# A change to a kernel

A Trainium2 kernel in Tile for eight cores. Each change is traced through the code before it is run; then its result is given, and at the end why.

## The inputs

From the reference program:

~~~python
kernel_name = 'mk_vit_tower_cls_d1_tok_img1024_r4_a092cb'
~~~

The reference program's inputs, by name, type and shape, before any split over the cores:

~~~text
x: bfloat16 [16, 3, 96, 96]
cls_tok: bfloat16 [1, 1, 256]
L0_tok_W: bfloat16 [256, 768]
L0_tok_b: bfloat16 [256]
L0_tok_cls_token: bfloat16 [1, 1, 256]
L0_tok_pos_embed: bfloat16 [1, 37, 256]
L0_attn_w_q: bfloat16 [16, 256, 64]
L0_attn_w_k: bfloat16 [16, 256, 64]
L0_attn_w_v: bfloat16 [16, 256, 64]
L0_attn_w_o: bfloat16 [1024, 256]
L0_ffn_Wr: bfloat16 [256, 8]
L0_ffn_br: bfloat16 [8]
L0_ffn_W1: bfloat16 [8, 256, 1024]
L0_ffn_b1: bfloat16 [8, 1024]
L0_ffn_W2: bfloat16 [8, 1024, 256]
L0_ffn_b2: bfloat16 [8, 256]
~~~

## The kernel

This version passes the check below. Lines that stand in the diff are not repeated here, as marked.

~~~python
import numpy as np
# ... lines 2 to 7 stand in the diff
ACTF = mybir.ActivationFunctionType
AX = mybir.AxisListType
NT = 76
GROUPS = [list(range(8))]
def input_shard_spec():
    return {
        "x": (("core_a", "core_b", "hbm"), None, None, None),
        "L0_ffn_W1": ("hbm", None, None),
        "L0_ffn_W2": ("hbm", None, None),
        "L0_ffn_b1": ("hbm", None),
        "L0_ffn_b2": ("hbm", None),
    }
def _tables():
    ident = np.eye(128, dtype=np.float32)
    ups = np.triu(np.ones((128, 128), np.float32), 1)
    sel = np.zeros((128, NT), np.float32)
    for b in range(2):
        for t in range(38):
            c = b * 38 + t
            if t == 0:
                sel[39, c] = 1.0
            elif t == 1:
                sel[0, c] = 1.0
                sel[38, c] = 1.0
            else:
                sel[t - 1, c] = 1.0
                sel[37, c] = 1.0
    cst = np.concatenate([ident, ups, sel], 1).astype(ml_dtypes.bfloat16)
# ... lines 36 to 347 stand in the diff
~~~

## The check

Each version is built for the chip and then run in the instruction-level simulator with its race detector on. The run must end, and the outputs must be finite and agree with the reference within bounds. A version can fail by a data race, a semaphore race, a deadlock, NaN or inf, wrong values, a read of memory that it has not written, or a refusal by the build. The simulator fills memory that was never written with NaN and refuses most reads of bytes that still belong to an earlier tile. Tile gives a tile its slot at its first write; tiles of one tag take their slots in the order in which the code first writes them, while other ready work may be reordered; a deadlock over slots is found when the kernel is built.

## Change 1, to the kernel above

~~~diff
--- before.py
+++ after.py
@@ -2,6 +2,8 @@
 import ml_dtypes
 import concourse.bass as bass
 from concourse import mybir
+from concourse.engine_type import EngineType
+from concourse.libnrt import PhysicalAddress, get_dma_mask_from_physical, logical_to_physical_core_id
 BF = mybir.dt.bfloat16
 F32 = mybir.dt.float32
 ALU = mybir.AluOpType
@@ -36,312 +38,378 @@
     blk = np.zeros((8, 8 * NT), np.float32)
     for hc in range(8):
         blk[hc, hc * NT:(hc + 1) * NT] = 1.0
-    mt = np.zeros((8, 128, 34), np.float32)
+    par = np.zeros((8, 128, 2 * NT + 10), np.float32)
     for r in range(8):
+        par[r, :, 0:NT] = r % 2
+        par[r, :, NT:2 * NT] = 1 - r % 2
         for c in range(8):
-            mt[r, :, c] = c < r
-            mt[r, :, 8 + c] = c < (r ^ 1)
-            mt[r, :, 16 + c] = c == r
-            mt[r, :, 24 + c] = c == (r ^ 1)
-        mt[r, :, 32] = r % 2 == 0
-        mt[r, :, 33] = r % 2 == 1
-    return cst, blk.astype(ml_dtypes.bfloat16), mt.reshape(8 * 128, 34)
+            par[r, :, 2 * NT + c] = c < 2 * (r // 2)
+        par[r, :, 2 * NT + 8] = 1 - r % 2
+        par[r, :, 2 * NT + 9] = r % 2
+    return cst, blk.astype(ml_dtypes.bfloat16), par.reshape(8 * 128, 2 * NT + 10).astype(ml_dtypes.bfloat16)
+def _phys(arm, r):
+    return logical_to_physical_core_id(arm.logical - arm.logical % 8 + r, arm.node_id_4)
+def _engines(arm, s, d):
+    return get_dma_mask_from_physical(_phys(arm, s), _phys(arm, d))
+def _send(cc, arm, r, dst, src, sem):
+    pa = PhysicalAddress.from_phys(_phys(arm, r))
+    cc.remote_dma(dst, src, remote_sem=sem, pid=pa.pnc, routing_id=pa.rid,
+                  dma_engine_mask=_engines(arm, arm.logical % 8, r))
 def kernel(tc, ins, outs):
     nc = tc.nc
-    pid = nc.partition_id()
-    cst_np, blk_np, mt_np = _tables()
+    pid = nc.gpsimd.partition_id()
+    cst_np, blk_np, par_np = _tables()
     cst_d = nc.inline_tensor(cst_np, name="cst_tab")
     blk_d = nc.inline_tensor(blk_np, name="blk_tab")
-    mt_d = nc.inline_tensor(mt_np, name="mask_tab")
+    par_d = nc.inline_tensor(par_np, name="par_tab")
     x, W = ins["x"], ins["L0_tok_W"]
     W1, W2 = ins["L0_ffn_W1"], ins["L0_ffn_W2"]
+    V_, S_, G_, T_ = nc.vector, nc.scalar, nc.gpsimd, nc.tensor
+    POOL = [mybir.EngineType.Pool]
     with tc.sbuf_pool(name="sb", bufs=1) as P, tc.sbuf_pool(name="wk", bufs=2) as WK, \
-            tc.psum_pool(name="pa", bufs=3) as PA, tc.psum_pool(name="pb", bufs=2) as PB:
-        nc.scalar.preload_act_table_set("natural_log_exp_and_others")
-        x48 = P.tile([128, 2 + NT * 16], BF, name="x48")
-        nc.gpsimd.memset(x48[:], 0.0)
+            tc.psum_pool(name="pa", bufs=3) as PA, tc.psum_pool(name="pb", bufs=2) as PB, \
+            tc.manual_schedule():
+        S_.preload_act_table_set("natural_log_exp_and_others")
+        wpad = P.tile([128, 512], BF, name="wpad")
+        V_.memset(wpad[:], 0.0)
+        x96 = P.tile([96, 1232], BF, name="x96")
+        V_.memset(x96[:, 0:1216].rearrange("p (b f) -> p b f", b=2)[:, :, 0:40], 0.0)
+        V_.memset(x96[:, 1216:1232], 0.0)
+        ones = P.tile([128, 128], BF, name="ones")
+        V_.memset(ones[:], 1.0)
+        eps = P.tile([128, 1], F32, name="eps")
+        V_.memset(eps[:], 1e-5)
+        Wsb = P.tile([128, 2, 768], BF, name="Wsb")
         cst = P.tile([128, 256 + NT], BF, name="cst")
-        nc.scalar.dma_start(out=cst[:], in_=cst_d[:, :])
+        nc.sync.dma_start(out=Wsb[:, 0], in_=W[0:128, :])
+        S_.dma_start(out=cst[:], in_=cst_d[:, :])
+        nc.sync.dma_start(out=Wsb[:, 1], in_=W[128:256, :])
         ident = cst[:, 0:128]
         ups = cst[:, 128:256]
         sel0 = cst[:, 256:256 + NT]
-        k = 0
-        for s_ in range(2):
-            for b in range(2):
-                for c in range(3):
-                    o = x48[s_ * 64 + c * 16:s_ * 64 + c * 16 + 16, 1 - s_ + (b * 38 + 2) * 16:1 - s_ + (b * 38 + 38) * 16]
-                    (nc.sync, nc.scalar)[k % 2].dma_start(
-                        out=o.rearrange("p (i w) -> p i w", w=96),
-                        in_=x[b, c].rearrange("(i p) w -> p i w", p=16))
-                    k += 1
-        Wsb = P.tile([128, 2, 768], BF, name="Wsb")
-        nc.sync.dma_start(out=Wsb[:], in_=W.rearrange("(a e) d -> e a d", a=2))
+        def load_x(eng, s_, b, c):
+            lo = 8 - 8 * s_ + (b * 38 + 2) * 16
+            o = x96[32 * c + s_:32 * c + 32:2, lo:lo + 576]
+            eng.dma_start(out=o.rearrange("p (i w) -> p i w", w=96), in_=x[b, c].rearrange("(i p) w -> p i w", p=16))
         ptab = P.tile([40, 256], BF, name="ptab")
-        nc.scalar.dma_start(out=ptab[0:37], in_=ins["L0_tok_pos_embed"][0])
-        nc.scalar.dma_start(out=ptab[37:38], in_=ins["L0_tok_b"][:].unsqueeze(0))
-        nc.scalar.dma_start(out=ptab[38:39], in_=ins["L0_tok_cls_token"][0])
-        nc.scalar.dma_start(out=ptab[39:40], in_=ins["cls_tok"][0])
-        wq, wk, wv = [], [], []
+        for k in range(2):
+            load_x(S_, 0, 0, k)
+            load_x(nc.sync, 1, 0, k)
+        load_x(S_, 0, 0, 2)
+        load_x(G_, 1, 0, 2)
+        for k in range(3):
+            load_x(G_, 0, 1, k)
+            load_x(G_, 1, 1, k)
+        G_.dma_start(out=ptab[0:37], in_=ins["L0_tok_pos_embed"][0])
+        G_.dma_start(out=ptab[37:38], in_=ins["L0_tok_b"][:].unsqueeze(0))
+        G_.dma_start(out=ptab[38:39], in_=ins["L0_tok_cls_token"][0])
+        G_.dma_start(out=ptab[39:40], in_=ins["cls_tok"][0])
         qkv = []
         for nm in ("q", "k", "v"):
-            if nm == "v":
-                t = P.tile([128, 16, 2, 64], BF, name="w" + nm)
-                nc.sync.dma_start(out=t[:], in_=ins["L0_attn_w_" + nm].rearrange("h (p j) k -> p h j k", j=2))
-            else:
-                t = P.tile([128, 2, 1024], BF, name="w" + nm)
-                for j in range(2):
-                    nc.sync.dma_start(out=t[:, j].rearrange("p (h k) -> p h k", k=64),
-                                      in_=ins["L0_attn_w_" + nm].rearrange("h (p j) k -> j p h k", j=2)[j])
+            t = P.tile([128, 8, 4, 64], BF, name="w" + nm)
+            src = ins["L0_attn_w_" + nm].rearrange("(i x) (p j) k -> x p i (j k)", x=2, j=4)
+            for xx in range(2):
+                nc.sync.dma_start(out=t[xx * 64:xx * 64 + 64].rearrange("p i j k -> p i (j k)"), in_=src[xx])
             qkv.append(t)
         wq, wk, wv = qkv
         wo = P.tile([128, 8, 256], BF, name="wo")
         nc.sync.dma_start(out=wo[:], in_=ins["L0_attn_w_o"].rearrange("(i p) d -> p i d", p=128))
+        yT4 = P.tile([128, 4, 2, 64], BF, name="yT4")
+        G_.memset(yT4[:], 0.0)
+        QT = P.tile([128, 8, 2, 64], BF, name="QT")
+        G_.memset(QT[:], 0.0)
+        pes = []
+        for ch in range(2):
+            pe = P.tile([128, 4, 2, 64], BF, name=f"pe{ch}")
+            G_.memset(pe[:], 0.0)
+            pes.append(pe)
         Wr = P.tile([128, 2, 8], BF, name="Wr")
-        nc.scalar.dma_start(out=Wr[:], in_=ins["L0_ffn_Wr"].rearrange("(j p) e -> p j e", j=2))
+        G_.dma_start(out=Wr[:], in_=ins["L0_ffn_Wr"].rearrange("(j p) e -> p j e", j=2))
         br = P.tile([1, 8], BF, name="br")
-        nc.scalar.dma_start(out=br[:], in_=ins["L0_ffn_br"][:].unsqueeze(0))
-        mt = P.tile([128, 34], F32, name="mt")
-        nc.gpsimd.dma_start(out=mt[:], in_=mt_d[bass.ds(pid * 128, 128), :])
-        blk = P.tile([8, 8 * NT], BF, name="blk")
-        nc.gpsimd.dma_start(out=blk[:], in_=blk_d[:, :])
-        b1 = P.tile([8, 4, 128], BF, name="b1")
-        nc.gpsimd.dma_start(out=b1[:], in_=ins["L0_ffn_b1"].rearrange("e (c p) -> c e p", p=128))
-        b2 = P.tile([1, 4, 256], BF, name="b2")
-        nc.gpsimd.dma_start(out=b2[:], in_=ins["L0_ffn_b2"][:].unsqueeze(0))
+        G_.dma_start(out=br[:], in_=ins["L0_ffn_br"][:].unsqueeze(0))
+        par = P.tile([128, 2 * NT + 10], BF, name="par")
+        G_.dma_start(out=par[:], in_=par_d[bass.ds(pid * 128, 128), :])
+        blk = P.tile([64, 4 * NT], BF, name="blk")
+        b1 = P.tile([64, 4, 128], BF, name="b1")
+        for c in range(2):
+            G_.dma_start(out=blk[32 * c:32 * c + 4], in_=blk_d[4 * c:4 * c + 4, c * 4 * NT:(c + 1) * 4 * NT])
+            G_.dma_start(out=b1[32 * c:32 * c + 4],
+                         in_=ins["L0_ffn_b1"].rearrange("e (c q p) -> c q e p", c=2, p=128)[c])
+        b2 = P.tile([8, 2, 256], BF, name="b2")
+        G_.memset(b2[:], 0.0)
+        for g in range(2):
+            G_.dma_start(out=b2[4 * g:4 * g + 4, g], in_=ins["L0_ffn_b2"][:])
+        parf = P.tile([128, 10], F32, name="parf")
+        G_.tensor_copy(parf[:], par[:, 2 * NT:2 * NT + 10])
         w1s, w2s = [], []
         for e in range(4):
             w1 = P.tile([128, 2, 1024], BF, name=f"w1_{e}")
             nc.sync.dma_start(out=w1[:], in_=W1[e].rearrange("(j p) h -> p j h", j=2))
+            w1s.append(w1)
+        for e in range(4):
             w2 = P.tile([128, 8, 256], BF, name=f"w2_{e}")
             nc.sync.dma_start(out=w2[:], in_=W2[e].rearrange("(c p) d -> p c d", p=128))
-            w1s.append(w1)
             w2s.append(w2)
-        ones = P.tile([128, 128], BF, name="ones")
-        nc.vector.memset(ones[:], 1.0)
-        WT = P.tile([128, 8, 256], BF, name="WT")
-        nc.vector.memset(WT[:], 0.0)
-        for q in range(4):
-            ps = PA.tile([128, 2, 2, 128], BF, name="a2", tag="a2")
-            for m2 in range(2):
-                for a in range(2):
-                    for s_ in range(2):
-                        pw = 2 * (2 * q + m2) + s_
-                        nc.tensor.transpose(ps[s_ * 64:s_ * 64 + 48, m2, a], Wsb[:, a, pw::16], ident)
-            for s_ in range(2):
-                r = slice(s_ * 64, s_ * 64 + 48)
-                (nc.vector.tensor_copy if q % 2 == 0 else nc.scalar.copy)(
-                    WT[r, 2 * q:2 * q + 2].rearrange("p k e -> p (k e)"), ps[r].rearrange("p k a e -> p (k a e)"))
-        hps = PB.tile([128, 512], F32, name="hps", tag="b1")
-        nc.tensor.matmul(hps[:NT, :256], sel0[:40], ptab[:], start=True, stop=False)
-        for m in range(8):
-            nc.tensor.matmul(hps[:NT, :256], x48[:112, 1 + 2 * m:1 + 2 * m + 16 * (NT - 1) + 1:16], WT[:112, m],
-                             start=False, stop=(m == 7))
-        eps = P.tile([128, 1], F32, name="eps")
-        nc.vector.memset(eps[:], 1e-5)
-        def layernorm(src, dst_list, nm):
-            st = P.tile([128, 6], F32, name="st" + nm)
-            nc.vector.bn_stats(st[:NT], src)
-            ag = P.tile([128, 2], F32, name="ag" + nm)
-            nc.vector.bn_aggr(ag[:NT], st[:NT])
-            rs = P.tile([128, 1], F32, name="rs" + nm)
-            nc.scalar.activation(rs[:NT], ag[:NT, 1:2], ACTF.Ln, bias=eps[:NT])
-            nc.scalar.activation(rs[:NT], rs[:NT], ACTF.Exp, scale=-0.5)
-            for d in dst_list:
-                nc.vector.tensor_scalar(d, src, ag[:NT, 0:1], rs[:NT], ALU.subtract, ALU.mult)
-        h0 = P.tile([128, 256], F32, name="h0")
-        nc.scalar.copy(h0[:NT], hps[:NT, :256])
-        ybf = P.tile([128, 256], BF, name="ybf")
-        y32 = P.tile([128, 256], F32, name="y32")
-        layernorm(hps[:NT, :256], [ybf[:NT], y32[:NT]], "1")
-        hy = P.tile([128, 256], F32, name="hy")
-        nc.gpsimd.tensor_add(hy[:NT], h0[:NT], y32[:NT])
-        yps = PB.tile([128, 2, NT], BF, name="yps", tag="b1")
-        for j in range(2):
-            nc.tensor.transpose(yps[:, j], ybf[:NT, j::2], ident[:NT, :NT])
-        yT = P.tile([128, 2, 2, 64], BF, name="yT")
-        nc.gpsimd.memset(yT[:], 0.0)
-        nc.vector.tensor_copy(yT[:, :, :, 0:38], yps[:].rearrange("p j (b t) -> p j b t", b=2))
-        QT = P.tile([128, 8, 2, 38], BF, name="QT")
-        KT = P.tile([128, 8, 2, 38], BF, name="KT")
-        for wt, dst, eng in ((wq, QT, "v"), (wk, KT, "s")):
-            ps = PA.tile([128, 2, 512], F32, name="a2q", tag="a2")
-            for i in range(8):
-                for j in range(2):
-                    nc.tensor.matmul(
-                        ps[:, i // 4, (i % 4) * NT:(i % 4) * NT + NT],
-                        wt[:, j, i * 128:(i + 1) * 128], yT[:, j, :, 0:38], start=(j == 0), stop=(j == 1))
-            o = dst[:].rearrange("p (c i) b t -> p c (i b t)", c=2)
-            if eng == "v":
-                nc.vector.tensor_copy(o, ps[:, :, 0:304])
-            else:
-                nc.scalar.copy(o, ps[:, :, 0:304])
-        V = P.tile([128, 1024], BF, name="V")
-        psv = PA.tile([128, 2, 512], F32, name="a2v", tag="a2")
-        for n in range(2):
+        yp = P.tile([128, 2, NT], BF, name="yp")
+        rp = P.tile([128, 16], BF, name="rp")
+        rall = P.tile([128, 8, 16], BF, name="rall")
+        pin = P.tile([128, 2, NT], BF, name="pin")
+        fin = P.tile([128, 8, 256], BF, name="fin")
+        rt = P.tile([128, 16], BF, name="rt")
+        G_.memset(rt[:], 0.0)
+        G_.memset(fin[:], 0.0)
+        with tc.collective(replica_groups=GROUPS, shared_outs=[yp[:], rp[:], rall[:], pin[:], fin[:]], sems=5) as cc:
+            s_y, s_rp, s_ra, s_pin, s_fin = cc.sems
+            junk = PB.tile([128, 512], F32, name="junk", tag="b1")
+            def warm(n):
+                for _ in range(n):
+                    T_.matmul(junk[:], wpad[:, 0:128], wpad[:], start=True, stop=True)
+            warm(8)
+            WT = P.tile([96, 8, 256], BF, name="WT")
+            k = 0
+            for a in range(2):
+                for mh in range(2):
+                    ps = PA.tile([96, 4, 128], BF, name="a2", tag="a2")
+                    for m in range(4):
+                        T_.transpose(ps[:, m], Wsb[:, a, 4 * mh + m::8], ident)
+                    (V_.tensor_copy if k % 2 == 0 else S_.copy)(WT[:, 4 * mh:4 * mh + 4, a * 128:a * 128 + 128], ps[:])
+                    k += 1
+            hps = PB.tile([128, 512], F32, name="hps", tag="b1")
+            for a in range(2):
+                sl = slice(a * 128, a * 128 + 128)
+                for m in range(8):
+                    T_.matmul(hps[:NT, sl], x96[:, 8 + m:8 + m + 16 * (NT - 1) + 1:16], WT[:, m, sl],
+                              start=(m == 0), stop=False)
+                T_.matmul(hps[:NT, sl], sel0[:40], ptab[:, sl], start=False, stop=True)
+            def ln_stats(src, nm):
+                st = P.tile([128, 6], F32, name="st" + nm)
+                V_.bn_stats(st[:NT], src)
+                ag = P.tile([128, 2], F32, name="ag" + nm)
+                V_.bn_aggr(ag[:NT], st[:NT])
+                rs = P.tile([128, 1], F32, name="rs" + nm)
+                S_.activation(rs[:NT], ag[:NT, 1:2], ACTF.Ln, bias=eps[:NT])
+                S_.activation(rs[:NT], rs[:NT], ACTF.Exp, scale=-0.5)
+                return ag, rs
+            ybf = P.tile([128, 256], BF, name="ybf")
+            ag, rs = ln_stats(hps[:NT, :256], "1")
+            V_.tensor_scalar(ybf[:NT], hps[:NT, :256], ag[:NT, 0:1], rs[:NT], ALU.subtract, ALU.mult)
+            r1 = P.tile([128, 2], F32, name="r1")
+            V_.tensor_scalar(r1[:NT, 0:1], rs[:NT], 1.0, None, ALU.add)
+            V_.tensor_tensor(r1[:NT, 1:2], rs[:NT], ag[:NT, 0:1], ALU.mult)
+            warm(5)
+            yps = PB.tile([128, 4, NT], BF, name="yps", tag="b1")
+            for j in range(4):
+                for xx in range(2):
+                    T_.transpose(yps[xx * 64:xx * 64 + 64, j], ybf[:NT, j::4], ident[:NT, :NT])
+            V_.tensor_copy(yT4[:, :, :, 0:38], yps[:].rearrange("p j (b t) -> p j b t", b=2))
+            hy = P.tile([128, 256], F32, name="hy")
+            V_.tensor_scalar(hy[:NT], hps[:NT, :256], r1[:NT, 0:1], r1[:NT, 1:2], ALU.mult, ALU.subtract)
+            KT = P.tile([128, 8, 2, 38], BF, name="KT")
+            for wt, dst in ((wq, QT), (wk, KT)):
+                ps = PA.tile([128, 2, 512], F32, name="a2q", tag="a2")
+                for c in range(2):
+                    for i in range(4):
+                        for j in range(4):
+                            for xx in range(2):
+                                r = slice(xx * 64, xx * 64 + 64)
+                                T_.matmul(ps[r, c, i * NT:i * NT + NT], wt[r, 4 * c + i, j], yT4[r, j, :, 0:38],
+                                          start=(j == 0), stop=(j == 3))
+                    o = dst[:, 4 * c:4 * c + 4].rearrange("p i b t -> p (i b) t")[:, :, 0:38]
+                    i_ = ps[:, c, 0:304].rearrange("p (g t) -> p g t", t=38)
+                    (V_.tensor_copy if c == 0 else S_.copy)(o, i_)
+            spss, nmx = [], []
+            for ch in range(2):
+                sps = PB.tile([128, 4, 2, 38], F32, name="sps", tag="b1")
+                for ii in range(4):
+                    for b in range(2):
+                        for xx in range(2):
+                            r = slice(xx * 64, xx * 64 + 64)
+                            T_.matmul(sps[r, ii, b], QT[r, 4 * ch + ii, b], KT[r, 4 * ch + ii, b],
+                                      start=True, stop=False)
+                mx = WK.tile([128, 8], BF, name="mx")
+                with nc.allow_low_precision("row maximum as the softmax shift"):
+                    V_.tensor_reduce(mx[:], sps[:].rearrange("p i b t -> p (i b) t"), AX.X, ALU.max, negate=True)
+                spss.append(sps)
+                nmx.append(mx)
+            psv = PA.tile([128, 2, 512], F32, name="a2v", tag="a2")
+            def vmm(js):
+                for j in js:
+                    for xx in range(2):
+                        r = slice(xx * 64, xx * 64 + 64)
+                        T_.matmul(psv[:, xx], yT4[r, j].rearrange("p b t -> p (b t)"), wv[r, :, j],
+                                  start=(j == 0), stop=(j == 3))
+            def fold(ch):
+                T_.matmul(spss[ch][:].rearrange("p i b t -> p (i b) t"), ident,
+                          nmx[ch][:].unsqueeze(2).to_broadcast([128, 8, 38]), start=False, stop=True)
+            vmm((0, 1))
+            fold(0)
+            vmm((2, 3))
+            fold(1)
+            warm(2)
+            Vs = P.tile([128, 2, 512], BF, name="Vs")
+            pus = []
+            for ch in range(2):
+                pu = WK.tile([128, 8, 38], BF, name="pu")
+                S_.activation(pu[:], spss[ch][:].rearrange("p i b t -> p (i b) t"), ACTF.Exp, scale=0.125)
+                pus.append(pu)
+                if ch == 0:
+                    S_.copy(Vs[:, 0], psv[:, 0])
+            V_.tensor_copy(Vs[:, 1], psv[:, 1])
+            zT = P.tile([128, 8, 2, 38], BF, name="zT")
+            ops = None
+            for ch in range(2):
+                sm = WK.tile([128, 8], F32, name="sm")
+                V_.tensor_reduce(sm[:], pus[ch][:], AX.X, ALU.add)
+                V_.reciprocal(sm[:], sm[:])
+                V_.tensor_tensor(pes[ch][:].rearrange("p i b t -> p (i b) t")[:, :, 0:38], pus[ch][:],
+                                 sm[:].unsqueeze(2).to_broadcast([128, 8, 38]), ALU.mult)
+                pps = PA.tile([128, 4, 128], BF, name="a2p", tag="a2")
+                for ii in range(4):
+                    T_.transpose(pps[:, ii], pes[ch][:, ii].rearrange("p b t -> p (b t)"), ident)
+                PT = WK.tile([128, 4, 128], BF, name="PT")
+                S_.copy(PT[:], pps[:])
+                zps = PA.tile([128, 2, 512], F32, name="a2z", tag="a2")
+                for ii in range(4):
+                    i = ch * 4 + ii
+                    for d in range(2):
+                        for xx in range(2):
+                            b = xx ^ d
+                            T_.matmul(zps[xx * 64:xx * 64 + 64, b, ii * 38:ii * 38 + 38],
+                                      Vs[b * 64:b * 64 + 38, xx, i * 64:i * 64 + 64],
+                                      PT[b * 64:b * 64 + 38, ii, xx * 64:xx * 64 + 38], start=True, stop=True)
+                S_.copy(zT[:, ch * 4:ch * 4 + 4].rearrange("p i b t -> p b i t"),
+                        zps[:, :, 0:152].rearrange("p b (i t) -> p b i t", t=38))
+                if ops is None:
+                    ops = PB.tile([128, 512], F32, name="ops", tag="b1")
+                for ii in range(4):
+                    i = ch * 4 + ii
+                    T_.matmul(ops[:NT, :256], zT[:, i].rearrange("p b t -> p (b t)"), wo[:, i],
+                              start=(i == 0), stop=(i == 7))
+            h2 = P.tile([128, 256], F32, name="h2")
+            V_.tensor_tensor(h2[:NT], ops[:NT, :256], hy[:NT], ALU.add)
+            warm2 = PB.tile([128, 512], F32, name="junk2", tag="b1")
+            for _ in range(5):
+                T_.matmul(warm2[:], wpad[:, 0:128], wpad[:], start=True, stop=True)
+            ag, rs = ln_stats(h2[:NT], "2")
+            S_.preload_act_table_set("gelu_and_others")
+            y2b = P.tile([128, 256], BF, name="y2b")
+            V_.tensor_scalar(y2b[:NT], h2[:NT], ag[:NT, 0:1], rs[:NT], ALU.subtract, ALU.mult)
+            y2ps = PB.tile([128, 2, NT], BF, name="y2ps", tag="b1")
             for j in range(2):
-                nc.tensor.matmul(psv[:, n], yT[:, j].rearrange("p b t -> p (b t)"),
-                                 wv[:, 8 * n:8 * n + 8, j], start=(j == 0), stop=(j == 1))
-        nc.vector.tensor_copy(V[:, 0:512], psv[:, 0])
-        nc.scalar.copy(V[:, 512:1024], psv[:, 1])
-        zT = P.tile([128, 8, 2, 38], BF, name="zT")
-        for ch in range(2):
-            sps = PB.tile([128, 4, 2, 38], F32, name="sps", tag="b1")
-            for ii in range(4):
-                i = ch * 4 + ii
-                for b in range(2):
-                    for xx in range(2):
-                        nc.tensor.matmul(sps[xx * 64:xx * 64 + 38, ii, b],
-                                         QT[xx * 64:xx * 64 + 64, i, b], KT[xx * 64:xx * 64 + 64, i, b],
-                                         start=True, stop=True)
-            S = sps[:].rearrange("p i b t -> p (i b) t")
-            mx = WK.tile([128, 8], F32, name="mx")
-            pe = WK.tile([128, 4, 2, 64], BF, name="pe")
-            nc.gpsimd.memset(pe[:], 0.0)
-            sd = WK.tile([128, 8, 38], F32, name="sd")
-            pu = WK.tile([128, 8, 38], F32, name="pu")
-            sm = WK.tile([128, 8], F32, name="sm")
-            for r in (slice(0, 38), slice(64, 102)):
-                nc.vector.tensor_reduce(mx[r], S[r], AX.X, ALU.max)
-                nc.vector.tensor_tensor(sd[r], S[r], mx[r].unsqueeze(2).to_broadcast([38, 8, 38]), ALU.subtract)
-                nc.scalar.activation(pu[r], sd[r], ACTF.Exp, scale=0.125)
-                nc.vector.tensor_reduce(sm[r], pu[r], AX.X, ALU.add)
-                nc.vector.reciprocal(sm[r], sm[r])
-                nc.vector.tensor_tensor(pe[r].rearrange("p i b t -> p (i b) t")[:, :, 0:38], pu[r],
-                                        sm[r].unsqueeze(2).to_broadcast([38, 8, 38]), ALU.mult)
-            pps = PA.tile([128, 4, 128], BF, name="a2p", tag="a2")
-            for ii in range(4):
-                nc.tensor.transpose(pps[:, ii], pe[:, ii].rearrange("p b t -> p (b t)"), ident)
-            PT = WK.tile([128, 4, 128], BF, name="PT")
-            nc.vector.tensor_copy(PT[:], pps[:])
-            zps = PA.tile([128, 2, 512], F32, name="a2z", tag="a2")
-            for ii in range(4):
-                i = ch * 4 + ii
-                for b in range(2):
-                    for xx in range(2):
-                        hd = 2 * i + xx
-                        nc.tensor.matmul(zps[xx * 64:xx * 64 + 64, b, ii * 38:ii * 38 + 38],
-                                         V[b * 64:b * 64 + 38, hd * 64:hd * 64 + 64],
-                                         PT[b * 64:b * 64 + 38, ii, xx * 64:xx * 64 + 38],
-                                         start=True, stop=True)
-            nc.scalar.copy(zT[:, ch * 4:ch * 4 + 4].rearrange("p i b t -> p b i t"), zps[:, :, 0:152].rearrange("p b (i t) -> p b i t", t=38))
-        ops = PB.tile([128, 512], F32, name="ops", tag="b1")
-        for i in range(8):
-            nc.tensor.matmul(ops[:NT, :256], zT[:, i].rearrange("p b t -> p (b t)"), wo[:, i],
-                             start=(i == 0), stop=(i == 7))
-        h2 = P.tile([128, 256], F32, name="h2")
-        nc.vector.tensor_add(h2[:NT], ops[:NT, :256], hy[:NT])
-        y2b = P.tile([128, 256], BF, name="y2b")
-        y2f = P.tile([128, 256], F32, name="y2f")
-        layernorm(h2[:NT], [y2b[:NT], y2f[:NT]], "2")
-        y2l = P.tile([128, 256], BF, name="y2l")
-        nc.gpsimd.tensor_sub(y2l[:NT], y2f[:NT], y2b[:NT])
-        y2ps = PB.tile([128, 2, NT], BF, name="y2ps", tag="b1")
-        for j in range(2):
-            nc.tensor.transpose(y2ps[:, j], y2b[:NT, j * 128:(j + 1) * 128], ident[:NT, :NT])
-        y2T = P.tile([128, 2, NT], BF, name="y2T")
-        nc.vector.tensor_copy(y2T[:], y2ps[:])
-        yall = P.tile([128, 8, 2 * NT], BF, name="yall")
-        with tc.collective(replica_groups=GROUPS, shared_outs=[yall[:]], sems=1) as cc:
-            (recv,) = cc.sems
-            inc = cc.remote_dma_broadcast_einops(yall[:], y2T[:].rearrange("p j t -> p (j t)"), remote_sem=recv,
-                                                 repeat="R p f -> S p R f")
-            cc.wait_inc(recv, inc, acquire=[yall[:]])
-        yp = P.tile([128, 2, NT], BF, name="yp")
-        ysrc = yall[:].rearrange("p r (j t) -> p r j t", j=2)
-        ytmp = P.tile([128, 8, 2 * NT], BF, name="ytmp")
-        nc.vector.tensor_tensor(ytmp[:], yall[:], mt[:, 24:32].unsqueeze(2).to_broadcast([128, 8, 2 * NT]), ALU.mult)
-        with nc.allow_low_precision("one nonzero term"):
-            nc.vector.tensor_reduce(yp[:].rearrange("p j t -> p (j t)"), ytmp[:].rearrange("p r f -> p f r"), AX.X, ALU.add)
-        y2lps = PB.tile([128, 2, NT], BF, name="y2lps", tag="b1")
-        for j in range(2):
-            nc.tensor.transpose(y2lps[:, j], y2l[:NT, j * 128:(j + 1) * 128], ident[:NT, :NT])
-        y2lT = P.tile([128, 2, NT], BF, name="y2lT")
-        nc.vector.tensor_copy(y2lT[:], y2lps[:])
-        lps = PB.tile([128, 8], F32, name="lps", tag="b1")
-        for j in range(2):
-            nc.tensor.matmul(lps[:NT], y2T[:, j], Wr[:, j], start=(j == 0), stop=False)
-            nc.tensor.matmul(lps[:NT], y2lT[:, j], Wr[:, j], start=False, stop=False)
-        nc.tensor.matmul(lps[:NT], ones[0:1, :NT], br[:], start=False, stop=True)
-        lg = P.tile([128, 8], F32, name="lg")
-        nc.vector.tensor_copy(lg[:NT], lps[:NT])
-        top = P.tile([128, 8], F32, name="top")
-        nc.vector.max(top[:NT], lg[:NT])
-        dv = P.tile([128, 1], F32, name="dv")
-        nc.vector.tensor_sub(dv[:NT], top[:NT, 0:1], top[:NT, 1:2])
-        th = P.tile([128, 1], F32, name="th")
-        nc.scalar.activation(th[:NT], dv[:NT], ACTF.Tanh, scale=0.5)
-        g = P.tile([128, 2], F32, name="g")
-        nc.vector.tensor_scalar(g[:NT, 0:1], th[:NT], -0.5, 0.5, ALU.mult, ALU.add)
-        rt = P.tile([128, 16], BF, name="rt")
-        nc.gpsimd.memset(rt[:], 0.0)
-        eq1 = P.tile([128, 8], F32, name="eq1")
-        nc.vector.tensor_scalar(rt[:NT, 0:8], lg[:NT], top[:NT, 1:2], None, ALU.is_ge)
-        nc.vector.tensor_scalar(eq1[:NT], lg[:NT], top[:NT, 0:1], th[:NT], ALU.is_ge, ALU.mult)
-        nc.vector.scalar_tensor_tensor(rt[:NT, 8:16], rt[:NT, 0:8], g[:NT, 0:1], eq1[:NT], ALU.mult, ALU.add)
-        rall = P.tile([128, 8, 16], BF, name="rall")
-        with tc.collective(replica_groups=GROUPS, shared_outs=[rall[:]], sems=1) as cc:
-            (recv,) = cc.sems
-            inc = cc.remote_dma_broadcast_einops(rall[:], rt[:], remote_sem=recv, repeat="R p f -> S p R f")
-            cc.wait_inc(recv, inc, acquire=[rall[:]])
-        wg = []
-        for g_ in range(2):
-            pre = P.tile([128, 8, 8], F32, name=f"pre{g_}")
-            nc.vector.tensor_tensor(pre[:NT], rall[:NT, :, 0:8],
-                                    mt[:NT, 8 * g_:8 * g_ + 8].unsqueeze(2).to_broadcast([NT, 8, 8]), ALU.mult)
-            pres = P.tile([128, 8], BF, name=f"pres{g_}")
-            slf = P.tile([128, 8, 16], F32, name=f"slf{g_}")
-            nc.vector.tensor_tensor(slf[:NT], rall[:NT],
-                                    mt[:NT, 16 + 8 * g_:24 + 8 * g_].unsqueeze(2).to_broadcast([NT, 8, 16]), ALU.mult)
-            sg = P.tile([128, 16], BF, name=f"sg{g_}")
-            with nc.allow_low_precision("small integers, one-term sums"):
-                nc.vector.tensor_reduce(pres[:NT], pre[:NT].rearrange("p c e -> p e c"), AX.X, ALU.add)
-                nc.vector.tensor_reduce(sg[:NT], slf[:NT].rearrange("p c e -> p e c"), AX.X, ALU.add)
-            rps = PB.tile([128, 8], F32, name="rps", tag="b1")
-            nc.tensor.matmul(rps[:NT], ups[:NT, :NT], sg[:NT, 0:8], start=True, stop=False)
-            nc.tensor.matmul(rps[:NT], ones[:NT, :NT], pres[:NT], start=False, stop=True)
-            wk_ = P.tile([128, 8], F32, name=f"wkp{g_}")
-            nc.vector.scalar_tensor_tensor(wk_[:NT], rps[:NT], 152.0, sg[:NT, 8:16], ALU.is_lt, ALU.mult)
-            w4 = P.tile([128, 4], F32, name=f"w4{g_}")
-            nc.vector.tensor_scalar(w4[:NT], wk_[:NT, 0:4], mt[:NT, 32:33], None, ALU.mult)
-            nc.vector.scalar_tensor_tensor(w4[:NT], wk_[:NT, 4:8], mt[:NT, 33:34], w4[:NT], ALU.mult, ALU.add)
-            wg.append(w4)
-        zero = P.tile([128, 256], F32, name="zero")
-        nc.gpsimd.memset(zero[:], 0.0)
-        send = P.tile([128, 2, 256], BF, name="send")
-        nc.gpsimd.memset(send[:], 0.0)
-        for g_, yg in enumerate((y2T, yp)):
-            acc = h2 if g_ == 0 else zero
-            for e in range(4):
+                T_.transpose(y2ps[:, j], y2b[:NT, j * 128:(j + 1) * 128], ident[:NT, :NT])
+            y2T = P.tile([128, 2, NT], BF, name="y2T")
+            V_.tensor_copy(y2T[:], y2ps[:])
+            for arm in tc.SwitchCoreId(POOL):
+                _send(cc, arm, arm.logical % 8 ^ 1, yp[:].rearrange("p j t -> p (j t)"),
+                      y2T[:].rearrange("p j t -> p (j t)"), s_y)
+            cc.wait_inc(s_y, 16, acquire=[yp[:]])
+            lps = PB.tile([128, 8], F32, name="lps", tag="b1")
+            for j in range(2):
+                T_.matmul(lps[:NT], y2T[:, j], Wr[:, j], start=(j == 0), stop=False)
+            T_.matmul(lps[:NT], ones[0:1, :NT], br[:], start=False, stop=True)
+            lg = P.tile([128, 8], F32, name="lg")
+            top = P.tile([128, 8], F32, name="top")
+            dv = P.tile([128, 1], F32, name="dv")
+            th = P.tile([128, 1], F32, name="th")
+            g2 = P.tile([128, 1], F32, name="g2")
+            eq1 = P.tile([128, 8], F32, name="eq1")
+            def w1_unit(g, e):
+                yg = (y2T, yp)[g]
                 ps = PA.tile([128, 2, 512], F32, name="a2f", tag="a2")
                 for c in range(2):
-                    nc.tensor.matmul(ps[:, c, 0:304], b1[:, e], blk[:, c * 304:(c + 1) * 304], start=True, stop=False)
+                    r = slice(32 * c, 32 * c + 4)
+                    T_.matmul(ps[:, c, 0:304], b1[r, e], blk[r], start=True, stop=False)
+                for c in range(2):
                     for q in range(4):
                         hc = c * 4 + q
                         for j in range(2):
-                            nc.tensor.matmul(ps[:, c, q * NT:(q + 1) * NT], w1s[e][:, j, hc * 128:(hc + 1) * 128],
-                                             yg[:, j], start=False, stop=(j == 1 and q == 3))
-                hh = WK.tile([128, 8, NT], BF, name="hh")
-                nc.scalar.activation(hh[:].rearrange("p (c q) t -> p c (q t)", c=2), ps[:, :, 0:304], ACTF.Gelu)
-                p2 = PB.tile([128, 512], F32, name="p2", tag="b1")
-                nc.tensor.matmul(p2[:NT, :256], ones[0:1, :NT], b2[:, e], start=True, stop=False)
-                for hc in range(8):
-                    nc.tensor.matmul(p2[:NT, :256], hh[:, hc], w2s[e][:, hc], start=False, stop=(hc == 7))
-                if e < 3:
-                    nacc = P.tile([128, 256], F32, name=f"acc{g_}_{e}")
-                    dst = nacc[:NT]
+                            T_.matmul(ps[:, c, q * NT:(q + 1) * NT], w1s[e][:, j, hc * 128:(hc + 1) * 128],
+                                      yg[:, j], start=False, stop=(j == 1 and q == 3))
+                hh = P.tile([128, 8, NT], BF, name=f"hh{g}_{e}")
+                S_.activation(hh[:].rearrange("p (c q) t -> p c (q t)", c=2), ps[:, :, 0:304], ACTF.Gelu)
+                return hh
+            hs = {}
+            V_.tensor_copy(lg[:NT], lps[:NT])
+            V_.max(top[:NT], lg[:NT])
+            V_.tensor_tensor(dv[:NT], top[:NT, 0:1], top[:NT, 1:2], ALU.subtract)
+            V_.tensor_scalar(rt[:NT, 0:8], lg[:NT], top[:NT, 1:2], None, ALU.is_ge)
+            S_.activation(th[:NT], dv[:NT], ACTF.Tanh, scale=0.5)
+            V_.tensor_scalar(g2[:NT], th[:NT], -0.5, 0.5, ALU.mult, ALU.add)
+            V_.tensor_scalar(eq1[:NT], lg[:NT], top[:NT, 0:1], th[:NT], ALU.is_ge, ALU.mult)
+            V_.scalar_tensor_tensor(rt[:NT, 8:16], rt[:NT, 0:8], g2[:NT], eq1[:NT], ALU.mult, ALU.add)
+            for e in range(3):
+                hs[0, e] = w1_unit(0, e)
+            inc = cc.remote_dma_broadcast_einops(rall[:], rt[:], remote_sem=s_ra, repeat="R p f -> S p R f")
+            for arm in tc.SwitchCoreId(POOL):
+                _send(cc, arm, arm.logical % 8 ^ 1, rp[:], rt[:], s_rp)
+            cc.wait_inc(s_ra, inc, acquire=[rall[:]])
+            cc.wait_inc(s_rp, 16, acquire=[rp[:]])
+            pre = P.tile([128, 8, 8], BF, name="pre")
+            V_.tensor_tensor(pre[:NT], rall[:NT, :, 0:8], parf[:NT, 0:8].unsqueeze(2).to_broadcast([NT, 8, 8]), ALU.mult)
+            base = P.tile([128, 8], BF, name="base")
+            with nc.allow_low_precision("integers up to 6"):
+                V_.tensor_reduce(base[:NT], pre[:NT].rearrange("p c e -> p e c"), AX.X, ALU.add)
+            hs[0, 3] = w1_unit(0, 3)
+            hs[1, 0] = w1_unit(1, 0)
+            rk = PB.tile([128, 2, 8], F32, name="rk", tag="b1")
+            for g, (mine, other) in enumerate(((rt, rp), (rp, rt))):
+                T_.matmul(rk[:NT, g], ups[:NT, :NT], mine[:NT, 0:8], start=True, stop=False)
+                T_.matmul(rk[:NT, g], ones[:NT, :NT], base[:NT], start=False, stop=False)
+                T_.matmul(rk[:NT, g], par[:NT, g * NT:(g + 1) * NT], other[:NT, 0:8], start=False, stop=True)
+            G = P.tile([128, 2, 8], F32, name="G")
+            for g, mine in enumerate((rt, rp)):
+                V_.scalar_tensor_tensor(G[:NT, g], rk[:NT, g], 152.0, mine[:NT, 8:16], ALU.is_lt, ALU.mult)
+            Go = P.tile([128, 2, 4], F32, name="Go")
+            V_.tensor_scalar(Go[:NT], G[:NT, :, 4:8], parf[:NT, 9:10], None, ALU.mult)
+            Gs = P.tile([128, 8], BF, name="Gs")
+            V_.scalar_tensor_tensor(Gs[:NT].rearrange("p (g e) -> p g e", g=2), G[:NT, :, 0:4], parf[:NT, 8:9], Go[:NT],
+                                    ALU.mult, ALU.add)
+            hs[1, 1] = w1_unit(1, 1)
+            Gb = P.tile([128, 2, 4, NT], BF, name="Gb")
+            for g in (1, 0):
+                gps = PB.tile([128, 4, NT], F32, name="gps", tag="b1")
+                for e in range(4):
+                    T_.matmul(gps[:, e], Gs[:NT, 4 * g + e:4 * g + e + 1].to_broadcast([NT, 128]), ident[:NT, :NT],
+                              start=True, stop=True)
+                V_.tensor_copy(Gb[:, g], gps[:])
+            gtp = PB.tile([8, NT], BF, name="gtp", tag="b1")
+            T_.transpose(gtp[:], Gs[:NT, 0:8], ident[:NT, :NT])
+            gT = P.tile([8, NT], BF, name="gT")
+            V_.tensor_copy(gT[:], gtp[:])
+            hs[1, 2] = w1_unit(1, 2)
+            hs[1, 3] = w1_unit(1, 3)
+            parts = {}
+            for g in (1, 0):
+                acc = PB.tile([128, 2, NT], F32, name="acc", tag="b1")
+                for e in range(4):
+                    hg = P.tile([128, 8, NT], BF, name=f"hg{g}_{e}")
+                    V_.tensor_tensor(hg[:], hs[g, e][:], Gb[:, g, e].unsqueeze(1).to_broadcast([128, 8, NT]), ALU.mult)
+                    for d in range(2):
+                        if e == 0:
+                            T_.matmul(acc[:, d], b2[:, g, d * 128:(d + 1) * 128], gT[:], start=True, stop=False)
+                    for hc in range(8):
+                        for d in range(2):
+                            T_.matmul(acc[:, d], w2s[e][:, hc, d * 128:(d + 1) * 128], hg[:, hc], start=False,
+                                      stop=(e == 3 and hc == 7))
+                pt = P.tile([128, 2, NT], BF, name=f"part{g}")
+                V_.tensor_copy(pt[:], acc[:])
+                parts[g] = pt
+                if g == 1:
+                    for arm in tc.SwitchCoreId(POOL):
+                        _send(cc, arm, arm.logical % 8 ^ 1, pin[:].rearrange("p j t -> p (j t)"),
+                              pt[:].rearrange("p j t -> p (j t)"), s_pin)
+                    cc.wait_inc(s_pin, 16, acquire=[pin[:]])
+            tot = PB.tile([128, 512], F32, name="tot", tag="b1")
+            for k, src in enumerate((pin, parts[0])):
+                for d in range(2):
+                    T_.matmul(tot[:NT, d * 128:(d + 1) * 128], src[:, d], ident, start=(k == 0), stop=(k == 1))
+            res = P.tile([128, 256], BF, name="res")
+            V_.tensor_tensor(res[:NT], tot[:NT, :256], h2[:NT], ALU.add)
+            S_.copy(fin[:NT, 0], res[:NT])
+            for arm in tc.SwitchCoreId(POOL):
+                r = arm.logical % 8
+                if r:
+                    _send(cc, arm, 0, fin[:NT, r], res[:NT], s_fin)
                 else:
-                    dst = send[:NT, g_]
-                nc.vector.scalar_tensor_tensor(dst, p2[:NT, :256], wg[g_][:NT, e:e + 1], acc[:NT], ALU.mult, ALU.add)
-                acc = nacc
-        fin = P.tile([128, 8, 512], BF, name="fin")
-        with tc.collective(replica_groups=GROUPS, shared_outs=[fin[:]], sems=1) as cc:
-            (recv,) = cc.sems
-            inc = cc.remote_dma_broadcast_einops(fin[:], send[:].rearrange("p g f -> p (g f)"), remote_sem=recv,
-                                                 repeat="R p f -> S p R f")
-            cc.wait_inc(recv, inc, acquire=[fin[:]])
-        F = fin[:].rearrange("p (a b) f -> p a b f", b=2)
-        res = P.tile([128, 4, 2, 256], BF, name="res")
-        nc.vector.tensor_add(res[:NT, :, 0], F[:NT, :, 0, 0:256], F[:NT, :, 1, 256:512])
-        nc.gpsimd.tensor_add(res[:NT, :, 1], F[:NT, :, 1, 0:256], F[:NT, :, 0, 256:512])
-        out = outs[0][:].flatten_outer_dims().rearrange("(r p) f -> p r f", p=NT)
-        nc.sync.dma_start(out=out, in_=res[:NT].rearrange("p a b f -> p (a b) f"))
+                    cc.wait_inc(s_fin, sum(bin(_engines(arm, k, 0)).count("1") for k in range(1, 8)), acquire=[fin[:]])
+        nc.sync.dma_start(out=outs[0][:].flatten_outer_dims().rearrange("(r p) f -> p r f", p=NT), in_=fin[:NT])
~~~

### Trace

1. Hunks in order.
- Imports: `EngineType`, `PhysicalAddress`, the mask helpers.
- `_tables`: `mt` [1024,34] becomes `par` [1024,162] in bf16. New `_phys`, `_engines`, `_send`.
- Kernel head: `tc.manual_schedule()`, `wpad`, `x96` [96,1232] instead of `x48`, split `Wsb` loads.
- Loads: `load_x`, 64-row `wq/wk/wv`, padded `QT`/`pes`, 4-row `b1`/`blk`, 8-row `b2`, `parf`.
- One collective with five semaphores replaces three; point-to-point `_send` calls are added.
- PSUM: `PA` 3 slots of 2 banks, `PB` 2 slots of 1 bank, tag `b1`. New tiles `junk`, `junk2`, `rk`, `gps`, `gtp`, `acc`, `tot`.
- Attention: scores stay open until `fold`. Experts: the gate is applied before W2, `acc` accumulates over four experts, `tot` adds two parts, `fin` gathers on core 0.

2. `x96` contents. For `s_=0, b=0`, `lo = 8+32 = 40` and the run is 40..615; for `s_=1` it is 32..607. For b=1 the runs are 648..1223 and 640..1215. The memsets cover 0..39, 608..647 and 1216..1231. The stem reads `8+m+16*c`: first 8, middle (token 38, m=0) 616, last 8+7+1200 = 1215. Columns 616..623 and 632..639 lie in the memset and are not reached by any image write. Token 2 at column 40+m gets pixel m for `s_=0` and pixel m+8 for `s_=1`. Row 32c+2*row+s_ matches `Wsb[:, a, 4*mh+m::8]`, which has 96 columns. Closed by `o = x96[32 * c + s_:32 * c + 32:2, lo:lo + 576]`.

3. Stem accumulation in `hps`. For a=0, m=0 starts and `sel0` stops with `start=False, stop=True`; only then does a=1 start in the same bank. The second start clears bits over the bank, but the first half has no later matmul. No partial sum is lost.

4. Row tiles sharing a bank. In the Q/K projections xx=0 writes partitions 0-63 and xx=1 writes 64-127: separate quadrants. In `psv[:, xx]` each row tile has its own bank of the two-bank tile. In `zps` the row tile is b and the bank is also b. This closes by `zps[xx * 64:xx * 64 + 64, b, ...]`.

5. Can the `b1` slots hold these tiles? `junk` takes one and `hps` the other. `yps` is written while `hps` still awaits `hy`, and `warm(2)` writes `junk` after `fold(1)`. Kept in written order, `yps` would wait on `junk` or `hps`: `hy` follows the copy out of `yps`, and `warm(2)` follows both `sps` tiles. That would be a cycle. If ready work may move, `warm(2)` needs only `wpad`, and `hy` needs only `hps` and `r1`, so both can precede `yps`. Which holds depends on `tc.manual_schedule()`, whose body is not printed. This remains a possible build deadlock, not a settled one.

6. The score groups, `sps` [128,4,2,38] F32. Size is 304*4 = 1216 bytes, one bank. The loop writes eight regions per half with
`T_.matmul(sps[r, ii, b], QT[r, 4 * ch + ii, b], KT[r, 4 * ch + ii, b], start=True, stop=False)`.
The first is ii=0,b=0, columns 0..37; a middle one is ii=2,b=0, columns 152..189; the last is ii=3,b=1, columns 266..303. Does an earlier region keep its written-bits? The Trainium skill's PSUM page states that a matmul flagged first clears the bits of the whole 2 KiB bank over the quadrants it writes, leaving the data. Each region uses quadrants 0-1 (xx=0) or 2-3 (xx=1), so the next region's start clears the bits of the previous region with the same xx. After the loop only columns 266..303 are marked. The two xx halves do not disturb each other.

7. `fold(ch)` then writes all 304 columns with `start=False, stop=True`. Where the bit is clear, such a matmul overwrites. Columns 0..265 therefore become the negated row maximum alone; only 266..303 become score minus maximum. Does the vector maximum repair this? `tensor_reduce(mx...)` only reads `sps`, and that page says vector and scalar accesses do not alter the bits. The `Exp` reads `spss[ch]` afterwards, so in seven of eight groups every key gets one constant and attention is uniform. Everything is finite, and `reciprocal` sees a positive sum. The values are wrong.

8. `acc` [128,2,NT]: 152*4 = 608 bytes, one bank. At e=0 the loop starts d=0, then starts d=1 in the same bank and quadrants. The first W2 matmul onto d=0 (`start=False`, hc=0) finds clear bits and overwrites, dropping the `b2` term there; d=1 keeps its own. The middle trip e=1,hc=4 and the last e=3,hc=7 add normally. Half the features lose the gated bias.

9. `tot`: k=0 starts columns 0..127 from `pin`, then columns 128..255. At k=1 the d=0 matmul has `start=False` over cleared bits, so `parts[0]` replaces the `pin` sum. The partner's contribution is lost for 128 of 256 features. d=1 adds correctly.

10. Other shared-bank groups. In `rk` all three matmuls of g=0 finish before g=1 starts. `gps` has only one-matmul groups. In `lps` and `ops` there is a single group. In `w1_unit` one start covers columns 0..303 of bank c before the additions. Closed by `start=True, stop=False` on the `blk` matmul.

11. Routing tables. `base` sums cores below `2*(r//2)`. For r=0 none; for r=3 cores 0 and 1; for r=7 cores 0..5. The odd core adds the partner through `par[:, 0:NT] = r % 2`, and the partner's rank uses `1 - r % 2`. Order is kept; 6 is the largest count, exact in bf16.

12. Remote traffic. `s_y`, `s_rp`, `s_pin` each have one sender and one wait of 16; `s_ra` waits `inc`; `s_fin` waits for the sum of mask bits over seven senders. Each wait acquires its buffer before its first reader. Whether a pair's mask has 16 engines is in helpers not printed. `rt`'s padding rows are cleared by `G_.memset(rt[:], 0.0)` before the sends. Local `fin` slots are zeroed too.

13. Weighing. The overlapping starts in step 6 do not depend on scheduling: TensorE matmuls complete in program order, and the fold cannot restore cleared bits. Steps 8 and 9 add two losses of the same kind. The slot cycle of step 5 would be met earlier, at build, but only if written order is binding. The residual doubt is whether the builder turns each `start` into exactly the bank-wide clear. On the printed lines, finite but wrong values are expected.

Verdict before the run: it gives wrong values (chance of passing: 35 in 100).

### Result

The version deadlocked.

~~~text
concourse.bass_interp.DeadlockException: Deadlock detected!
Tile yps_276 (needed by I-277, InstMatmult from kernel.py::203) is waiting for a slot of tag 'b1' of pool 'pb' (bufs=2); all of that tag's slots are held by hps_240, junk_206.
If the tiles on a line above must be live at the same time, raise bufs= for their tag or give some of them another tag.
Core 0, ins I-278, InstMatmult from kernel.py::203 deadlocked waiting for instruction I-277, InstMatmult from kernel.py::203 to start in instruction I-278
Core 0, ins I-279, InstMatmult from kernel.py::203 deadlocked waiting for instruction I-277, InstMatmult from kernel.py::203 to start in instruction I-279
Core 0, ins I-281, InstMatmult from kernel.py::203 deadlocked waiting for instruction I-279, InstMatmult from kernels/tile_own_d
~~~

## Trying a fix

Step 5 found it: `yps_276` is the tile waiting at I-277, and `hps_240` and `junk_206` are the holders of both `b1` slots. The later lines wait behind I-277; the last is cut. Fresh warm tiles fit tag `a2`. Steps 6 to 9's lost sums are mended too.

~~~diff
--- before.py
+++ after.py
@@ -161,6 +161,6 @@
         with tc.collective(replica_groups=GROUPS, shared_outs=[yp[:], rp[:], rall[:], pin[:], fin[:]], sems=5) as cc:
             s_y, s_rp, s_ra, s_pin, s_fin = cc.sems
-            junk = PB.tile([128, 512], F32, name="junk", tag="b1")
             def warm(n):
+                junk = PA.tile([128, 512], F32, name="junk", tag="a2")
                 for _ in range(n):
                     T_.matmul(junk[:], wpad[:, 0:128], wpad[:], start=True, stop=True)
@@ -221,4 +221,5 @@
             for ch in range(2):
                 sps = PB.tile([128, 4, 2, 38], F32, name="sps", tag="b1")
+                T_.matmul(sps[:].rearrange("p i b t -> p (i b t)"), wpad[:, 0:128], wpad[:, 0:304], start=True, stop=False)
                 for ii in range(4):
                     for b in range(2):
@@ -226,5 +227,5 @@
                             r = slice(xx * 64, xx * 64 + 64)
                             T_.matmul(sps[r, ii, b], QT[r, 4 * ch + ii, b], KT[r, 4 * ch + ii, b],
-                                      start=True, stop=False)
+                                      start=False, stop=False)
                 mx = WK.tile([128, 8], BF, name="mx")
                 with nc.allow_low_precision("row maximum as the softmax shift"):
@@ -382,4 +383,5 @@
             for g in (1, 0):
                 acc = PB.tile([128, 2, NT], F32, name="acc", tag="b1")
+                T_.matmul(acc[:].rearrange("p d t -> p (d t)"), wpad[:, 0:128], wpad[:, 0:2 * NT], start=True, stop=False)
                 for e in range(4):
                     hg = P.tile([128, 8, NT], BF, name=f"hg{g}_{e}")
@@ -387,5 +389,5 @@
                     for d in range(2):
                         if e == 0:
-                            T_.matmul(acc[:, d], b2[:, g, d * 128:(d + 1) * 128], gT[:], start=True, stop=False)
+                            T_.matmul(acc[:, d], b2[:, g, d * 128:(d + 1) * 128], gT[:], start=False, stop=False)
                     for hc in range(8):
                         for d in range(2):
@@ -401,6 +403,6 @@
                     cc.wait_inc(s_pin, 16, acquire=[pin[:]])
             tot = PB.tile([128, 512], F32, name="tot", tag="b1")
-            for k, src in enumerate((pin, parts[0])):
-                for d in range(2):
+            for d in range(2):
+                for k, src in enumerate((pin, parts[0])):
                     T_.matmul(tot[:NT, d * 128:(d + 1) * 128], src[:, d], ident, start=(k == 0), stop=(k == 1))
             res = P.tile([128, 256], BF, name="res")
~~~

Every tile of `b1` now finds a slot whose last use stands earlier in the code, and the warm tiles in `a2` also wait only on earlier copies. A zero matmul over all 304 or 152 columns opens `sps` and `acc` once, and `tot` finishes each half before the next starts. The remaining risks lie in code the deadlock hid: the masks behind the counts of 16, the five-semaphore collective, and partial row tiles following a full one. Chance of passing: 66 in 100.

The patched version stopped with an error in the simulator.

~~~text
concourse.bass_interp.WorkerFailure: Worker process crashed during simulation: 1 (exit code 1), 2 (exit code 1), 3 (exit code 1), 4 (exit code 1), 5 (exit code 1), 6 (exit code 1), 7 (exit code 1), 8 (exit code 1)
Worker 1 raised RuntimeError: Attempt to read from psum tensor sps_424 but that data is in the middle of an accumulation group.
(The other workers' errors are in this exception's `raised`, and on stderr.)
~~~

### A second try, on top of the first

The slot deadlock is gone: all eight workers now run and crash in simulation, and the printed error is worker 1's. It exposes a fault that the deadlock hid. The score matmuls end with `stop=False`, as in the change, and only `fold(ch)` has `stop=True`. Between them `V_.tensor_reduce(mx[:], sps...)` reads `sps_424`, so that read falls inside an open group. The skill's PSUM page allows such a synchronised read on hardware, but the check refuses it. The repair tried here closes the scores before the maximum and still opens one complete group for the fold. Recomputing the scores in `fold`, between a zero opener and the existing closing matmul, does both and never adds to a closed group. In `acc`, `d=0` also stops before the last `d=1` addition; only that last addition should stop.

~~~diff
--- before.py
+++ after.py
@@ -221,5 +221,4 @@
             for ch in range(2):
                 sps = PB.tile([128, 4, 2, 38], F32, name="sps", tag="b1")
-                T_.matmul(sps[:].rearrange("p i b t -> p (i b t)"), wpad[:, 0:128], wpad[:, 0:304], start=True, stop=False)
                 for ii in range(4):
                     for b in range(2):
@@ -227,5 +226,5 @@
                             r = slice(xx * 64, xx * 64 + 64)
                             T_.matmul(sps[r, ii, b], QT[r, 4 * ch + ii, b], KT[r, 4 * ch + ii, b],
-                                      start=False, stop=False)
+                                      start=True, stop=True)
                 mx = WK.tile([128, 8], BF, name="mx")
                 with nc.allow_low_precision("row maximum as the softmax shift"):
@@ -241,4 +240,12 @@
                                   start=(j == 0), stop=(j == 3))
             def fold(ch):
+                T_.matmul(spss[ch][:].rearrange("p i b t -> p (i b t)"), wpad[:, 0:128], wpad[:, 0:304],
+                          start=True, stop=False)
+                for ii in range(4):
+                    for b in range(2):
+                        for xx in range(2):
+                            r = slice(xx * 64, xx * 64 + 64)
+                            T_.matmul(spss[ch][r, ii, b], QT[r, 4 * ch + ii, b], KT[r, 4 * ch + ii, b],
+                                      start=False, stop=False)
                 T_.matmul(spss[ch][:].rearrange("p i b t -> p (i b) t"), ident,
                           nmx[ch][:].unsqueeze(2).to_broadcast([128, 8, 38]), start=False, stop=True)
@@ -393,5 +400,5 @@
                         for d in range(2):
                             T_.matmul(acc[:, d], w2s[e][:, hc, d * 128:(d + 1) * 128], hg[:, hc], start=False,
-                                      stop=(e == 3 and hc == 7))
+                                      stop=(e == 3 and hc == 7 and d == 1))
                 pt = P.tile([128, 2, NT], BF, name=f"part{g}")
                 V_.tensor_copy(pt[:], acc[:])
~~~

The maximum now reads closed one-matmul groups. `fold` rewrites the same tile as one group, opened and closed over all 304 columns, before `Exp` reads it. No slot is added, and the rewrite waits only on `mx`, which stands earlier. `acc` closes once, like the passing kernel's first expert matmuls. The unexercised remote sends and their counts of 16 remain the main risk, with bf16 rounding in the gates behind them. Chance of passing: 66 in 100.

The patched version passed the check.

The run confirms that the build gets past slot allocation and that the scores may be read once their groups are closed; the patched version was not run on a chip. The patch cures the slot fault. It gives up a fold onto the existing scores: `fold` repeats 16 score matmuls per half behind a zero matmul. No run tested alone the zero opener or the late stop of `acc`, or the new loop order of `tot`.

## Why change 1 failed

A tile's slot is free only after its last access, and with two `b1` slots a third tile cannot be written while both holders have accesses queued behind it. `junk` lasted to `warm(2)`, `hps` to the `hy` line. Before the change there was no `junk`, and `h0` and the layernorm read `hps` ahead of `yps`.

The runs add a second rule, which comes from the simulator's message: PSUM must not be read while its accumulation group is open. Before the change each score matmul had `start=True, stop=True`, so the maximum read closed groups. For this rule the patch satisfies the check; hardware allows a synchronised read of a partial sum.

On a chip. The build stops while the instructions are being ordered, so no program exists and nothing reaches a chip.

The trace in hindsight. Step 5 traced the right cycle and then let it go: "This remains a possible build deadlock, not a settled one." It left open whether `warm(2)` and `hy` might be moved ahead of `yps`, although the diff adds `tc.manual_schedule()`, whose name points to written order. Step 13 then ranked the wrong values of steps 6 to 9 above a fault met earlier, at build.

Moving `hy` alone would not have helped: the second `sps` would still need the slot of `junk`, whose last write follows `fold(1)`, which adds into that `sps`. The printed lifetimes showed this.

Steps 6 to 9 recount correctly against the PSUM page of the Trainium skill, but no run showed those wrong values. Step 7 looked at the maximum's read of `sps` only for its effect on the bits. It did not ask whether the check allows a read before `stop=True`, and the first try missed this too.

To carry over. When tiles are kept in written order and one stays in use past later tiles of its tag, list for each slot of its tag the last access in written order, and check that no tile of the tag must be written before that access while the other slots are held. Then, for the simulator's check, see that each read of a PSUM tile comes after the `stop=True` of its group.
